# A change to a kernel

A Trainium2 kernel in raw Bass. Each change is traced through the code before it is run; then its result is given, and at the end why.

## The inputs

From the reference program:

~~~python
kernel_name = 'mk_vit_tower_d2_tok_img768_r4_dcd939'
~~~

The reference program's inputs, by name, type and shape:

~~~text
x: float32 [8, 3, 128, 128]
L0_tok_W: float32 [192, 768]
L0_tok_b: float32 [192]
L0_attn_w_inp: float32 [1, 192, 576]
L0_attn_b_inp: float32 [576]
L0_attn_w_out: float32 [1, 192, 192]
L0_attn_b_out: float32 [192]
L0_attn_omega: float32 [16, 16]
L0_ffn_Wg: float32 [192, 4]
L0_ffn_bg: float32 [4]
L0_ffn_Wge: float32 [4, 192, 8]
L0_ffn_bge: float32 [4, 8]
L0_ffn_W1: float32 [32, 192, 768]
L0_ffn_b1: float32 [32, 768]
L0_ffn_W2: float32 [32, 768, 192]
L0_ffn_b2: float32 [32, 192]
L1_attn_Wq: float32 [192, 192]
L1_attn_bq: float32 [192]
L1_attn_Wk: float32 [192, 192]
L1_attn_bk: float32 [192]
L1_attn_Wv: float32 [192, 192]
L1_attn_bv: float32 [192]
L1_attn_Wo: float32 [192, 192]
L1_attn_bo: float32 [192]
L1_ffn_gate_weight: float32 [8, 192]
L1_ffn_gate_bias: float32 [8]
L1_ffn_w1: float32 [8, 128, 192]
L1_ffn_w2: float32 [8, 192, 128]
L1_ffn_w3: float32 [8, 128, 192]
L1_ffn_sw1: float32 [128, 192]
L1_ffn_sw2: float32 [192, 128]
L1_ffn_sw3: float32 [128, 192]
~~~

## The kernel

This version passes the check below. Parts that the changes do not touch are left out, as marked.

~~~python
import math
from contextlib import ExitStack, nullcontext
import numpy as np
import concourse.bass as bass
from concourse import mybir
F32 = mybir.dt.float32
I32 = mybir.dt.int32
U32 = mybir.dt.uint32
F16 = mybir.dt.float16
ALU = mybir.AluOpType
ACT = mybir.ActivationFunctionType
X = mybir.AxisListType.X
P = 128
NIMG, NCH, IMG, PATCH = 8, 3, 128, 16
SIDE = IMG // PATCH
SEQ = SIDE * SIDE
TOK = NIMG * SEQ
NT = TOK // P
IPT = P // SEQ
D = 192
DA, DB = P, D - P
PD = NCH * PATCH * PATCH
KP = PD // P
H, HD = 12, 16
HPAD = 32
HG = P // HPAD
HB = H // HG
NPAIR = H // 2
VW = HD + 1
LN_EPS = 1e-5
RFM_EPS = 1e-6
G, EG = 4, 8
NE = G * EG
HID = 768
KH = HID // P
PICKS = 4
NOV = (TOK * PICKS) // P - 1
XW = D + DB
RING = 4
STEPS = 8
ROUNDS = NE // STEPS
OV_ROUNDS = -(-NOV // STEPS)
OVPAD = (OV_ROUNDS + 1) * STEPS
# ... lines 44 to 46 left out
N1 = E1 + 1
BIG = 1.0e30
BANK = 512
# ... lines 50 to 57 stand in the diff
def shape_constants():
    c = np.zeros((P, NCONST), np.float32)
    def put(name, a):
        c[:, CONST[name][0]:CONST[name][1]] = a
# ... lines 62 to 68 stand in the diff
    ang = pos.astype(np.float32)[:, None] * freq[None, :]
# ... lines 70 to 76 stand in the diff
    put("index", np.arange(NOV)[None, :])
    put("row", row[:, None])
    put("token", row[:, None] + P * np.arange(NT)[None, :] - TOK)
    put("y_row", row[:, None] + P * np.arange(NT)[None, :] - PICKS * TOK)
# ... lines 81 to 86 stand in the diff
    out[:, 0], out[0:DB, 1] = w[0:DA], w[DA:D]
    if twice:
        out[DB:P, 1] = w[DA:D]
    return out
def rows_of(v):
    return np.broadcast_to(v[None, :], (P, v.shape[0]))
def by_parity(v):
    return np.repeat(v.reshape(NPAIR, 2, HD).transpose(1, 0, 2).reshape(2, D // 2), SEQ, axis=0)
def packed(*parts):
    return np.ascontiguousarray(np.concatenate([np.asarray(a, np.float32).reshape(a.shape[0], -1) for a in parts], axis=1))
def laid_out(i):
    a = {}
    x = i["x"].reshape(NIMG, NCH, SIDE, PATCH, SIDE, PATCH).transpose(1, 3, 5, 0, 2, 4).reshape(KP, P, NT, P)
    a["patches"] = packed(x.transpose(1, 2, 0, 3))
    a["tok_w"] = packed(i["L0_tok_W"].T.reshape(KP, P, D).transpose(1, 0, 2))
# ... lines 102 to 110 stand in the diff
    b1T[:, :, 0:NE] = i["L0_ffn_b1"].reshape(NE, KH, P).transpose(2, 1, 0)
    wge = i["L0_ffn_Wge"].transpose(1, 0, 2).reshape(D, NE)
    a["route_in"] = packed(columns(np.concatenate([i["L0_ffn_Wg"], wge], axis=1), True), rows_of(i["L0_ffn_bg"]), rows_of(i["L0_ffn_bge"].reshape(NE)), b1T,
# ... lines 114 to 124 left out
def vit_tower(nc, dram, consts, out, dbg=None):
    es = ExitStack()
    with es:
        def sb(name, shape, dt=F32):
            return es.enter_context(nc.sbuf_tensor(name, shape, dt))
        def sem(name):
            return es.enter_context(nc.semaphore(name))
# ... lines 132 to 134 left out
        def const(name, rows=P, cols=None):
            a, b = CONST[name]
            return cst[0:rows, a:(b if cols is None else a + cols)]
# ... lines 138 to 142 left out
        def views(tile, *shapes):
            out, at = [], 0
            for shape in shapes:
                n = math.prod(shape)
                v = tile[:, at:at + n]
# ... lines 148 to 165 stand in the diff
        mv = sb("mv", [P, NT, 2])
# ... lines 167 to 176 stand in the diff
        turned = sb("turned", [P, NT, 2 * D])
        probs = sb("probs", [P, NT, H, SEQ])
        probsT = sb("probsT", [P, NT, NPAIR, P])
        patchesT = probsT[:, :, :, :].rearrange("p t j n -> p t (j n)").rearrange("p t (k n) -> p t k n", k=KP)
        rowmax = sb("rowmax", [P, NT, H])
        v_bd = sb("v_bd", [P, NIMG, NPAIR, 2 * VW])
        rden = sb("rden", [P, NT, H])
        att = sb("att", [P, NT, XW])
        attT = sb("attT", [P, NT, 2, P])
# ... lines 186 to 209 left out
        pick_g, pick_e = sb("pick_g", [P, 2, NT, G]), sb("pick_e", [P, 2, NT, NE])
        pick_gates = sb("pick_gates", [P, PICKS, NT, G])
        pick_w = sb("pick_w", [P, PICKS * NT])
# ... lines 213 to 219 stand in the diff
        hidden = turned[:, :, :].rearrange("p t n -> p (t n)").rearrange("p (b c n) -> p b c n", b=2, c=KH)
        after_probs = probs[:, :, :, :].rearrange("p t h k -> p (t h k)")
        y_back = qk_padT[:, :, :, :].rearrange("p t j n -> p t (j n)").rearrange("p t (k d) -> p t k d", k=PICKS)
# ... lines 223 to 227 left out
        silu = after_probs[:, 0:2 * TOK].rearrange("p (b n) -> p b n", b=2)
        gated = after_probs[:, 2 * TOK:4 * TOK].rearrange("p (b n) -> p b n", b=2)
# ... lines 230 to 244 stand in the diff
        probsT_mm, probsT_sb = sem("probsT_mm"), sem("probsT_sb")
        att_mm, att_ready, attT_mm, attT_sb, proj_mm = sem("att_mm"), sem("att_ready"), sem("attT_mm"), sem("attT_sb"), sem("proj_mm")
        route_dma, xn_dma = sem("route_dma"), sem("xn_dma")
        logits_mm, chosen_ready, counts_mm, count_col_mm = sem("logits_mm"), sem("chosen_ready"), sem("counts_mm"), sem("count_col_mm")
        tables_ready, onehot_ready, ids_mm, ids_sb = sem("tables_ready"), sem("onehot_ready"), sem("ids_mm"), sem("ids_sb")
        pool_may = sem("pool_may")
        gates_centred, gates_exp, comb_ready = sem("gates_centred"), sem("gates_exp"), sem("comb_ready")
        extra_col_ready, extra_at_mm, ov_onehot_ready, ov_mm, tile_info_ready = (
            sem("extra_col_ready"), sem("extra_at_mm"), sem("ov_onehot_ready"), sem("ov_mm"), sem("tile_info_ready"))
        b1T_sb = sem("b1T_sb")
        combT_mm, combT_sb, b2_mm, b2_added = sem("combT_mm"), sem("combT_sb"), sem("b2_mm"), sem("b2_added")
        w_dma, x_dma, y_dma = ([sem(f"{n}{u}") for u in range(RING)] for n in ("w_dma", "x_dma", "y_dma"))
        rowsT_mm, rowsT_sb, up_mm, gelu_done, down_mm, y_ready = (
            sem("rowsT_mm"), sem("rowsT_sb"), sem("up_mm"), sem("gelu_done"), sem("down_mm"), sem("y_ready"))
        y_back_dma = [sem(f"y_back_dma{t}") for t in range(NT)]
        ffn_dma = sem("ffn_dma")
        qk_biased, rope_cos_part = sem("qk_biased"), sem("rope_cos_part")
# ... lines 262 to 265 left out
        ident = const("ident")
# ... lines 267 to 292 left out
        def _(sp):
# ... lines 294 to 314 left out
            for u in range(RING):
                sp.wait_ge(y_dma[u], 16 * ((tiles + (NE + RING - 1 - u)) // RING))
# ... lines 317 to 322 left out
        @block.gpsimd
        def _(pool):
# ... lines 325 to 335 stand in the diff
            for a in range(2):
                if a == 1:
# ... lines 338 to 340 left out
                    h_round = 0
                for t in range(NT):
# ... lines 343 to 351 stand in the diff
                        if not (first and u < RING):
                            pool.wait_ge(rowsT_mm, tile - RING + 1)
                        pool.sem_inc(pool_may, 1)
                        pool.indirect_dma_start(out=x_rows[:, x_u, :], out_offset=None, in_=xn_rows,
                                                in_offset=bass.IndirectOffsetOnAxis(ap=row_ids[:, u % STEPS, 0:1], axis=0),
                                                bounds_check=TOK - 1, oob_is_err=False).then_inc(x_dma[x_u], 16)
                    def send(i, ov_round, first, tiles):
                        for u in range(STEPS):
                            with where_tile(pool, tiles, ov_round, u):
                                with where_tile(pool, tiles, ov_round, u + IDS_AHEAD):
                                    gather(i, u + IDS_AHEAD)
                                pool.wait_ge(y_ready, i * STEPS + u + 1)
                                pool.sem_inc(pool_may, 1)
# ... lines 365 to 370 stand in the diff
                    rounds(pool, send)
                else:
                    for t in range(NT):
                        pool.wait_ge(qk_biased, t + 1)
                        pool.tensor_tensor(fexp[:, t].rearrange("p h f -> p (h f)").rearrange("p (m n) -> p m n", m=2),
                                           turned[:, t].rearrange("p (m n) -> p m n", m=2),
                                           const("rope_cos").unsqueeze(1).to_broadcast([P, 2, D]), ALU.mult).then_inc(rope_cos_part, 1)
        @block.scalar
        def _(act):
# ... lines 380 to 382 left out
            def turned_tokens(r):
                act.wait_ge(moments, (r + 1) * NT)
# ... lines 385 to 416 stand in the diff
            act.activation(gates[:, 1, :], gates[:, 1, :], ACT.Exp).then_inc(gates_exp, 1)
            def gelus(i, ov_round, first, tiles):
                for u in range(STEPS):
                    tile = i * STEPS + u
                    if first and u == 1:
                        act.wait_ge(ov_mm, 1)
                        act.copy(b1T[:, :, NE:NE + NOV], ps[:, 7, 256:256 + KH * NOV].rearrange("p (c e) -> p c e", c=KH)).then_inc(b1T_sb, 1)
                        act.copy(tile_expert[0:1, 0:NOV], ps[0:1, 7, 384:384 + NOV]).then_inc(tile_info_ready, 1)
                    with where_tile(act, tiles, ov_round, u):
                        act.wait_ge(up_mm, tile + 1)
                        for c in range(KH):
                            last = act.activation(hidden[:, u % 2, c, :], ps[:, 2 + 2 * (u % 2) + c // 3, (c % 3) * P:(c % 3 + 1) * P], ACT.Gelu,
                                                  bias=b1T[:, c, bass.ds(tile, 1)])
# ... lines 430 to 451 left out
        def _(pe):
            pe.wait_ge(wtok_dma, 16)
            for t in range(NT):
                pe.wait_ge(x_in_dma[t], 16)
                for k in range(KP):
# ... lines 457 to 481 stand in the diff
                    if TURN_BANK[a][t] in TURN_BANK[a][:t]:
# ... lines 483 to 492 stand in the diff
                    if t == 1:
                        pe.wait_ge(qk_padT_sb, NT * a + NT)
                        pe.wait_ge(v_sb, 4 * (a + 1))
                    if t >= 2:
                        pe.wait_ge(scores_read, NT * a + t - 1)
                    for i in range(HG):
                        for j in range(HB):
                            for b in range(IPT):
                                rows, cols = slice(i * HPAD, i * HPAD + HD), slice(b * SEQ, (b + 1) * SEQ)
                                last = nc.tensor.matmul(ps[b * SEQ:(b + 1) * SEQ, 4 * (t % 2) + i, j * SEQ:(j + 1) * SEQ],
                                                        qk_padT[rows, t, j, cols], qk_padT[rows, t, HB + j, cols], start=True, stop=True)
                    last.then_inc(scores_mm, 1)
                for t in range(NT):
                    pe.wait_ge(scores_read, NT * a + (3 if t < 2 else 4))
                    if a == 1:
                        pe.wait_ge(probs_exp, t + 1)
                    for j in range(NPAIR):
                        last = nc.tensor.transpose(ps[:, 2 * t + j // 3, (j % 3) * P:(j % 3 + 1) * P],
                                                   probs[:, t, 2 * j:2 * j + 2, :].rearrange("p h k -> p (h k)"), ident)
# ... lines 512 to 550 stand in the diff
                pe.wait_ge(xnT_sb, NT + t + 1)
                nc.tensor.matmul(ps[:, t, 0:G + NE], xnT[:, 0, t * P:(t + 1) * P], wroute[:, 0, :], start=True, stop=False)
            for t in range(NT):
                rows = slice(t % 2 * DB, (t % 2 + 1) * DB)
# ... lines 555 to 558 left out
            nc.tensor.matmul(seen[:, 0:NT], const("before"), chosen[:, :, :], start=True, stop=False)
            nc.tensor.matmul(seen[:, NT], const("ones"), chosen[:, NT - 1, :], start=False, stop=False)
            for later in range(1, NT + 1):
                n = min(NT + 1 - later, NT - 1)
                last = nc.tensor.matmul(seen[:, later:later + n], const("ones"), chosen[:, 0:n, :], start=False, stop=(later == NT))
            last.then_inc(counts_mm, 1)
            for t in range(NT):
                last = nc.tensor.matmul(ps[0:NE, 6, 0:1], chosen[:, t, :], const("ones", P, 1), start=(t == 0), stop=(t == NT - 1))
# ... lines 567 to 582 left out
            def up_in(i, u):
# ... lines 584 to 590 left out
                for c in range(KH // 2):
                    for half in range(2):
                        rows = slice(half * DB, (half + 1) * DB)
# ... lines 594 to 609 left out
                            nc.tensor.matmul(ps[0:1, 7, 384:384 + NOV], const("row", NE), ov_onehot[:, :], start=True, stop=True).then_inc(ov_mm, 1)
# ... lines 611 to 628 left out
            nc.tensor.matmul(ps[0:NE, 6, 1:2], const("before", NE, NE), extra_col[:, :], start=True, stop=True).then_inc(extra_at_mm, 1)
# ... lines 630 to 658 left out
            for t in range(NT):
                rows = slice(t % 2 * DB, (t % 2 + 1) * DB)
                last = nc.tensor.matmul(gate_out(t), xnT[rows, 1, t * P:(t + 1) * P], gate_wT[rows, 1, :], start=False, stop=True, skip_group_check=True)
            last.then_inc(gate_mm, 1)
            def up1(n, u, first=False):
# ... lines 664 to 668 left out
                for m in range(2):
                    rows = slice(m * DB, (m + 1) * DB)
# ... lines 671 to 693 left out
        def _(dve):
            steps = [0]
            def step(ins):
                steps[0] += 1
                ins.then_inc(dve_step, 1)
                return steps[0]
            def after(n):
                dve.wait_ge(dve_step, n)
            def layer_norm(r):
# ... lines 703 to 709 stand in the diff
                after(step(dve.bn_stats(stats[:, t], h[:, t])))
                dve.bn_aggr(mv[:, t], stats[:, t]).then_inc(moments, 1)
            def values_out(a):
                for g in range(2):
                    dve.wait_ge(v_mm, 2 * a + g + 1)
                    for q in range(2):
# ... lines 716 to 734 stand in the diff
                    if a == 0:
                        after(step(dve.tensor_scalar(rden[:, t], o[:, :, HD], RFM_EPS * HD, None, ALU.add)))
                        after(step(dve.reciprocal(rden[:, t], rden[:, t])))
                    else:
                        after(step(dve.reciprocal(rden[:, t], o[:, :, HD])))
                    dve.tensor_tensor(att[:, t, 0:D].rearrange("p (h c) -> p h c", c=HD), o[:, :, 0:HD],
                                      rden[:, t].unsqueeze(2).to_broadcast([P, H, HD]), ALU.mult).then_inc(att_ready, 1)
                for t in range(NT):
                    dve.wait_ge(proj_mm, NT * a + t + 1)
                    dve.wait_ge(hb_ready, NT * a + t + 1)
                    dve.tensor_tensor(h[:, t], ps[:, 2 * t, 0:D], hb[:, t], ALU.add).then_inc(h_ready, 1)
# ... lines 746 to 753 stand in the diff
                token_moments(0, t)
# ... lines 755 to 771 stand in the diff
            lg = ps[:, 0:NT, 0:G + NE]
            step(dve.tensor_tensor(ggl[:, :, :], lg[:, :, 0:G], broute[:, 0:G].unsqueeze(1).to_broadcast([P, NT, G]), ALU.add))
            after(step(dve.tensor_tensor(gel[:, :, :].rearrange("p (t g) e -> p t (g e)", t=NT), lg[:, :, G:G + NE],
                                         broute[:, G:G + NE].unsqueeze(1).to_broadcast([P, NT, NE]), ALU.add)))
            def top2(jobs):
                def each(ins):
                    after([step(ins(*job)) for job in jobs][-1])
                for r in range(2):
                    src = (lambda v, rest: rest) if r else (lambda v, rest: v)
# ... lines 781 to 811 left out
            count, place = ps[:, 7, NT * NE:(NT + 1) * NE], ps[:, 7, 0:NT * NE].rearrange("p (t e) -> p t e", t=NT)
            after(step(dve.scalar_tensor_tensor(out=home_place[:, :, :], in0=place, scalar=1.0, in1=chosen[:, :, :], op0=ALU.add, op1=ALU.mult)))
            after(codes_done)
            def mark(i, step_, ov_round=None):
# ... lines 816 to 820 left out
                if is_overflow(ov_round, step_):
                    ins = dve.scalar_tensor_tensor(out=onehot[:, b], in0=ov_place[:, :, one].to_broadcast([P, NT, P]),
# ... lines 823 to 831 left out
                dve.tensor_tensor(row_ids[:, step_ % STEPS, :], ps[:, step_ % 2, 2 * P:2 * P + 2], const("no_row"), ALU.add).then_inc(ids_sb, 1)
# ... lines 833 to 851 left out
            after(step(dve.tensor_tensor_scan(extra_sum[:, :], const("ones", P, 1 + NE), extra[:, :], 0.0, ALU.mult, ALU.add)))
# ... lines 853 to 859 left out
            after(step(dve.tensor_scalar(ov_from[:, :], const("index", NE), extra_at[:, 0:1], None, ALU.is_ge)))
            dve.scalar_tensor_tensor(out=ov_onehot[:, :], in0=const("index", NE), scalar=extra_end[:, 0:1], in1=ov_from[:, :],
                                     op0=ALU.is_lt, op1=ALU.mult).then_inc(ov_onehot_ready, 1)
# ... lines 863 to 965 left out
            def add_expert(n, u):
                dve.wait_ge(down1_mm, n + 1)
                dve.wait_ge(summed, n)
                for t in range(NT):
                    ins = dve.scalar_tensor_tensor(out=h[:, t], in0=ps[:, 6 - 2 * u + t // 2, (t % 2) * D:(t % 2 + 1) * D],
                                                   scalar=cw[:, t, bass.ds(n - 1, 1)], in1=h[:, t], op0=ALU.mult, op1=ALU.add)
                ins.then_inc(summed, 1)
# ... lines 973 to 976 left out
            for g in range(2):
                hg = h[:, 2 * g:2 * g + 2, :]
                ins = dve.tensor_tensor(hg, ps[:, 6 + g, 0:2 * D].rearrange("p (t d) -> p t d", t=2), hg, ALU.add)
            ins.then_inc(summed, 1)
            gate_product(2, 0)
            add_expert(1, 1)
            with dve.Fori(1, N1 // 2) as i:
                gate_product(2 * i + 1, 1)
                add_expert(2 * i, 0)
                gate_product(2 * i + 2, 0)
# ... lines 987 to 993 stand in the diff
    from concourse.bass_utils import run_bass_kernel_spmd
    nc = bacc.Bacc("TRN2", target_bir_lowering=False, num_devices=1)
# ... lines 996 to 1002 left out
~~~

## The check

Each version is built for the chip and then run in the instruction-level simulator with its race detector on. The run must end, and the outputs must be finite and agree with the reference within bounds. A version can fail by a data race, a semaphore race, a deadlock, NaN or inf, wrong values, a read of memory that it has not written, or a refusal by the build. The simulator fills memory that was never written with NaN and refuses most reads of bytes that still belong to an earlier tile.

## Change 1, to the kernel above

~~~diff
--- before.py
+++ after.py
@@ -50,8 +50,8 @@
 CONST = {}
 _at = 0
 for _name, _w in (("ident", P), ("causal", SEQ), ("future", SEQ), ("rope_cos", D), ("rope_sin", D),
-                  ("before", P), ("headblock", P // HD), ("earlier", EG), ("place", P),
-                  ("ones", P), ("index", NOV), ("row", 1), ("token", NT), ("y_row", NT), ("no_row", 2), ("ov_first", OVPAD), ("ln_eps", 1)):
+                  ("before", P), ("earlier", EG), ("place", P),
+                  ("ones", P), ("index", NOV), ("row", 1), ("token", NT), ("y_row", NT), ("no_row", 2), ("ov_first", OVPAD), ("ln_eps", 1), ("rfm_eps", 1)):
     CONST[_name] = (_at, _at + _w)
     _at += _w
 NCONST = _at
@@ -62,7 +62,7 @@
     row = np.arange(P)
     pos = row % SEQ
     put("ident", np.eye(P))
-    put("causal", np.arange(SEQ)[None, :] <= pos[:, None])
+    put("causal", np.arange(SEQ)[None, :] >= pos[:, None])
     put("future", -BIG * (np.arange(SEQ)[None, :] > pos[:, None]))
     half = D // 2
     freq = (1.0 / (np.float32(10000.0) ** (np.arange(half, dtype=np.float32) * np.float32(2.0) / np.float32(D)))).astype(np.float32)
@@ -70,7 +70,6 @@
     put("rope_cos", np.repeat(np.cos(ang), 2, axis=1))
     put("rope_sin", np.stack([-np.sin(ang), np.sin(ang)], axis=2).reshape(P, D))
     put("before", row[:, None] < row[None, :])
-    put("headblock", (row[:, None] // HD == np.arange(P // HD)[None, :]) * float(HD) ** -0.25)
     put("earlier", EG - np.arange(EG)[None, :])
     put("place", 1 + np.arange(P)[None, :])
     put("ones", 1.0)
@@ -81,6 +80,7 @@
     put("no_row", np.array([TOK, PICKS * TOK])[None, :])
     put("ov_first", P * np.arange(OVPAD)[None, :])
     put("ln_eps", LN_EPS)
+    put("rfm_eps", RFM_EPS)
     return c
 def columns(w, twice=False):
     out = np.zeros((P, 2, w.shape[1]), np.float32)
@@ -102,9 +102,12 @@
     omega = np.zeros((P // HD, HD, P // HD, HD), np.float32)
     for n in range(P // HD):
         omega[n, :, n, :] = i["L0_attn_omega"].T
-    a["attn0_rows"] = packed(rows_of(i["L0_tok_b"]), i["L0_attn_b_inp"][0:2 * D].reshape(3, P).T, by_parity(i["L0_attn_b_inp"][2 * D:]),
-                             rows_of(i["L0_attn_b_out"]), omega.reshape(P, P))
-    a["attn0_w"] = packed(columns(i["L0_attn_w_inp"][0], True), columns(i["L0_attn_w_out"][0]))
+    a["attn0_rows"] = packed(rows_of(i["L0_tok_b"]), omega.reshape(P, P), rows_of(i["L0_attn_b_out"]))
+    w, b = i["L0_attn_w_inp"][0], i["L0_attn_b_inp"]
+    with_b = np.concatenate([w, b[None, :]])
+    wv = columns(w[:, 2 * D:])
+    wv[DB, 1] = b[2 * D:]
+    a["attn0_w"] = packed(with_b[:, 0:2 * D].T.reshape(3, P, D + 1).transpose(1, 0, 2), wv, columns(i["L0_attn_w_out"][0]))
     a["attn1_in"] = packed(columns(np.concatenate([i["L1_attn_Wq"], i["L1_attn_Wk"], i["L1_attn_Wv"]], axis=1), True), columns(i["L1_attn_Wo"]),
                            rows_of(i["L1_attn_bq"]), rows_of(i["L1_attn_bk"]), by_parity(i["L1_attn_bv"]), rows_of(i["L1_attn_bo"]))
     b1T = np.zeros((P, KH, NE + OVPAD), np.float32)
@@ -148,18 +151,19 @@
                 out.append(v.rearrange("p (a b) -> p a b", a=shape[0]) if len(shape) == 2 else v)
                 at += n
             return out
-        attn0_rows = sb("attn0_rows", [P, 2 * D + 3 + D // 2 + P])
-        attn0_w = sb("attn0_w", [P, 8 * D])
+        attn0_rows = sb("attn0_rows", [P, 2 * D + P])
+        attn0_w = sb("attn0_w", [P, 3 * (D + 1) + 4 * D])
         attn1_in = sb("attn1_in", [P, 8 * D + 3 * D + D // 2])
         route_in = sb("route_in", [P, 3 * (G + NE) + KH * (NE + OVPAD) + 3 * E1])
         expert_rows = sb("expert_rows", [NE, HID + D])
-        btok, bqk0, bv0, bo0, omega_raw = views(attn0_rows, (D,), (3,), (D // 2,), (D,), (P,))
-        wqkv0, wo0 = views(attn0_w, (2, 3 * D), (2, D))
+        btok, omega_raw, bo0 = views(attn0_rows, (D,), (P,), (D,))
+        wqkT0, wv0, wo0 = views(attn0_w, (3, D + 1), (2, D), (2, D))
         wqkv1, wo1, bqk1, bv1, bo1 = views(attn1_in, (2, 3 * D), (2, D), (2 * D,), (D // 2,), (D,))
         wroute, broute, b1T, gate_wT, gate_b = views(route_in, (2, G + NE), (G + NE,), (KH, NE + OVPAD), (2, E1), (E1,))
         b1_rows, b2_rows = expert_rows[:, 0:HID], expert_rows[:, HID:HID + D]
-        bv, wo, bo = [bv0, bv1], [wo0, wo1], [bo0, bo1]
-        omega_bd = sb("omega_bd", [P, P])
+        wo, bo = [wo0, wo1], [bo0, bo1]
+        omega_bd = sb("omega_bd", [P, P + P // HD])
+        w_feat = sb("w_feat", [P, 2, 2 * D + 2 * H])
         h = sb("h", [P, NT, D])
         hb = sb("hb", [P, NT, D])
         stats = sb("stats", [P, NT, 6])
@@ -167,10 +171,8 @@
         rstd = sb("rstd", [P, NT, 1])
         xn = sb("xn", [P, NT, XW])
         xnT = sb("xnT", [P, 2, TOK])
-        qkT0 = sb("qkT0", [P, 3, TOK])
         qk_pad = sb("qk_pad", [P, NT, 2 * H, HPAD])
         qk_padT = sb("qk_padT", [P, NT, 2 * HB, P])
-        fsum = sb("fsum", [P, NT, 2 * H])
         foff = sb("foff", [P, NT, 2 * H])
         fmax = sb("fmax", [P, NT, 1])
         fexp = sb("fexp", [P, NT, 2 * H, HD])
@@ -213,7 +215,7 @@
         expert_w = sb("expert_w", [P, RING, HID + HID // 2 + KH * D])
         w1, w1_tail = expert_w[:, :, 0:HID], expert_w[:, :, HID:HID + HID // 2]
         w2 = expert_w[:, :, HID + HID // 2:].rearrange("p u (c d) -> p u c d", c=KH)
-        x_rows = qkT0[:, :, :].rearrange("p c n -> p (c n)")[:, 0:RING * XW].rearrange("p (u n) -> p u n", u=RING)
+        x_rows = sb("x_rows", [P, RING, XW])
         after_exp = fexp[:, :, :, :].rearrange("p t h f -> p (t h f)")
         x_rowsT = after_exp[:, 0:4 * P].rearrange("p (b c n) -> p b c n", b=2, c=2)
         y_rows = after_exp[:, 4 * P:4 * P + RING * D].rearrange("p (u n) -> p u n", u=RING)
@@ -230,15 +232,15 @@
         ps = es.enter_context(nc.psum_tensor("ps", [P, 8, BANK], F32))
         x_in_dma = [sem(f"x_in_dma{t}") for t in range(NT)]
         wtok_dma, const_dma, attn0_rows_dma, attn0_dma, attn1_dma = sem("wtok_dma"), sem("const_dma"), sem("attn0_rows_dma"), sem("attn0_dma"), sem("attn1_dma")
-        pads_zeroed = sem("pads_zeroed")
+        pads_zeroed, rows_zeroed = sem("pads_zeroed"), sem("rows_zeroed")
         embed_mm = sem("embed_mm")
         h_ready, hb_ready = sem("h_ready"), sem("hb_ready")
         moments, deviation = sem("moments"), sem("deviation")
         xn_ready, xnT_mm, xnT_sb = sem("xn_ready"), sem("xnT_mm"), sem("xnT_sb")
-        omega_sb = sem("omega_sb")
-        qkT0_mm, qkT0_sb = sem("qkT0_mm"), sem("qkT0_sb")
+        omega_step, omega_sb = sem("omega_step"), sem("omega_sb")
+        w_feat_mm, w_feat_sb = sem("w_feat_mm"), sem("w_feat_sb")
         v_mm, v_sb = sem("v_mm"), sem("v_sb")
-        qk_mm, feat_centred, feat_exp, qk_pad_ready = sem("qk_mm"), sem("feat_centred"), sem("feat_exp"), sem("qk_pad_ready")
+        qk_mm, feat_centred, qk_pad_ready = sem("qk_mm"), sem("feat_centred"), sem("qk_pad_ready")
         rope_sum = sem("rope_sum")
         qk_padT_mm, qk_padT_sb = sem("qk_padT_mm"), sem("qk_padT_sb")
         scores_mm, scores_read, centred, probs_exp = sem("scores_mm"), sem("scores_read"), sem("centred"), sem("probs_exp")
@@ -325,11 +327,14 @@
             pool.memset(qk_pad[:, :, :, HD:HPAD], 0.0).then_inc(pads_zeroed, 1)
             pool.memset(v_bd[:, :, :, :], 0.0).then_inc(pads_zeroed, 1)
             pool.memset(att[:, :, D:XW], 0.0).then_inc(pads_zeroed, 1)
-            pool.wait_ge(pads_zeroed, 3)
+            pool.memset(xn[:, :, D + 1:XW], 0.0).then_inc(pads_zeroed, 1)
+            pool.memset(xn[:, :, D:D + 1], 1.0).then_inc(pads_zeroed, 1)
+            pool.wait_ge(pads_zeroed, 5)
             for par in range(2):
                 pool.memset(v_bd[par * SEQ:(par + 1) * SEQ, :, :, par * VW + HD:par * VW + HD + 1], 1.0).then_inc(pads_zeroed, 1)
-            pool.wait_ge(pads_zeroed, 5)
+            pool.wait_ge(pads_zeroed, PADS)
             pool.wait_ge(const_dma, 16)
+            pool.memset(x_rows[:, :, :], 0.0).then_inc(rows_zeroed, 1)
             pool.tensor_copy(place16[:, :], const("place")).then_inc(tables_ready, 1)
             pool.tensor_copy(row_codes[:, :, :, 0], const("token").unsqueeze(2).to_broadcast([P, NT, NE])).then_inc(tables_ready, 1)
             pool.wait_ge(attn0_rows_dma, 16)
@@ -343,9 +348,6 @@
                     pool.wait_ge(h_ready, h_round * NT + t + 1)
                     pool.tensor_tensor(hb[:, t], h[:, t], bo[a][:, :], ALU.add).then_inc(hb_ready, 1)
                 if a == 0:
-                    for t in range(NT):
-                        pool.wait_ge(feat_exp, t + 1)
-                        pool.tensor_scalar(qk_pad[:, t, :, 0:HD], fexp[:, t], RFM_EPS, 1.0, ALU.add, ALU.mult).then_inc(qk_pad_ready, 1)
                     def gather(i, u, first=False):
                         tile, x_u = i * STEPS + u, u % RING
                         pool.wait_ge(ids_sb, tile + 1)
@@ -365,6 +367,7 @@
                                 pool.indirect_dma_start(out=y_picks, out_offset=bass.IndirectOffsetOnAxis(ap=row_ids[:, u, 1:2], axis=0),
                                                         in_=y_rows[:, u % RING, :], in_offset=None,
                                                         bounds_check=PICKS * TOK - 1, oob_is_err=False).then_inc(y_dma[u % RING], 16)
+                    pool.wait_ge(rows_zeroed, 1)
                     pool.wait_ge(xn_dma, 16)
                     for u in range(IDS_AHEAD):
                         gather(0, u, True)
@@ -385,32 +388,56 @@
                 act.activation(rstd[:, :, 0], mv[:, :, 1], ACT.Sqrt, bias=const("ln_eps")).then_inc(deviation, 1)
                 for t in range(NT):
                     act.wait_ge(xnT_mm, r * NT + t + 1)
-                    act.copy(xnT[:, :, t * P:(t + 1) * P], ps[:, 2 * t + 1, 0:2 * P].rearrange("p (c n) -> p c n", c=2)).then_inc(xnT_sb, 1)
+                    act.copy(xnT[:, :, t * P:(t + 1) * P], ps[:, TOKENS_BANK[r > 0][t], 0:2 * P].rearrange("p (c n) -> p c n", c=2)).then_inc(xnT_sb, 1)
+            act.wait_ge(w_feat_mm, 1)
+            for c, rows in ((0, slice(0, P)), (1, slice(0, DB + 1))):
+                w = ps[rows, 4 + c, 0:3 * (P + P // HD)].rearrange("p (b n) -> p b n", b=3)
+                act.copy(w_feat[rows, c, 0:2 * D].rearrange("p (b n) -> p b n", b=3), w[:, :, 0:P]).then_inc(w_feat_sb, 1)
+                act.copy(w_feat[rows, c, 2 * D:].rearrange("p (b n) -> p b n", b=3), w[:, :, P:]).then_inc(w_feat_sb, 1)
             turned_tokens(0)
-            act.wait_ge(attn0_rows_dma, 16)
-            for c in range(3):
-                act.wait_ge(qkT0_mm, c + 1)
-                act.activation(qkT0[:, c, :], ps[:, c, :], ACT.Identity, bias=bqk0[:, c:c + 1]).then_inc(qkT0_sb, 1)
-            for t in range(NT):
+            def features(t):
                 act.wait_ge(feat_centred, t + 1)
-                act.activation(fexp[:, t].rearrange("p h f -> p (h f)"), turned[:, t], ACT.Exp).then_inc(feat_exp, 1)
+                act.activation(qk_pad[:, t, :, 0:HD], turned[:, t].rearrange("p (h f) -> p h f", f=HD), ACT.Exp).then_inc(qk_pad_ready, 1)
+            def features_turned(t):
+                act.wait_ge(qk_padT_mm, t + 1)
+                bank = TURN_BANK[0][t]
+                act.activation(qk_padT[:, t].rearrange("p (b j) n -> p b (j n)", b=2), ps[:, bank:bank + 2, 0:HB * P], ACT.Identity,
+                               bias=const("rfm_eps")).then_inc(qk_padT_sb, 1)
+            def values_out(a):
+                for g in range(2):
+                    act.wait_ge(v_mm, 2 * a + g + 1)
+                    for q in range(2):
+                        rows = slice(q * SEQ, (q + 1) * SEQ)
+                        act.copy(v_bd[rows, 4 * g:4 * g + 4, :, q * VW:q * VW + HD],
+                                 ps[rows, 6 + g, 0:2 * D].rearrange("p (b j d) -> p b j d", b=4, d=HD)).then_inc(v_sb, 1)
+            def attention_out(a):
+                for t in range(NT):
+                    act.wait_ge(attT_mm, NT * a + t + 1)
+                    act.copy(attT[:, t], ps[:, 2 * t + 1, 0:2 * P].rearrange("p (c n) -> p c n", c=2)).then_inc(attT_sb, 1)
+            act.wait_ge(pads_zeroed, PADS)
+            features(0)
+            features(1)
+            values_out(0)
+            features_turned(0)
+            features(2)
+            features_turned(1)
+            features(3)
+            features_turned(2)
+            features_turned(3)
+            attention_out(0)
             def attention(a):
                 for t in range(NT):
                     act.wait_ge(qk_padT_mm, NT * a + t + 1)
                     bank = TURN_BANK[a][t]
                     act.copy(qk_padT[:, t].rearrange("p (b j) n -> p b (j n)", b=2), ps[:, bank:bank + 2, 0:HB * P]).then_inc(qk_padT_sb, 1)
-                if a == 1:
-                    for t in range(NT):
-                        act.wait_ge(centred, t + 1)
-                        act.activation(probs[:, t].rearrange("p h k -> p (h k)"), probs[:, t].rearrange("p h k -> p (h k)"),
-                                       ACT.Exp, scale=float(HD) ** -0.5).then_inc(probs_exp, 1)
-                for t in range(NT):
-                    act.wait_ge(probsT_mm, NT * a + t + 1)
+                for t in range(NT):
+                    act.wait_ge(centred, t + 1)
+                    act.activation(probs[:, t].rearrange("p h k -> p (h k)"), probs[:, t].rearrange("p h k -> p (h k)"),
+                                   ACT.Exp, scale=float(HD) ** -0.5).then_inc(probs_exp, 1)
+                for t in range(NT):
+                    act.wait_ge(probsT_mm, t + 1)
                     act.copy(probsT[:, t].rearrange("p (b j) n -> p b (j n)", b=2), ps[:, 2 * t:2 * t + 2, 0:NPAIR // 2 * P]).then_inc(probsT_sb, 1)
-                for t in range(NT):
-                    act.wait_ge(attT_mm, NT * a + t + 1)
-                    act.copy(attT[:, t], ps[:, 2 * t + 1, 0:2 * P].rearrange("p (c n) -> p c n", c=2)).then_inc(attT_sb, 1)
-            attention(0)
+                attention_out(a)
             turned_tokens(1)
             act.wait_ge(route_dma, 32)
             act.wait_ge(gates_centred, 1)
@@ -457,25 +484,103 @@
                     last = nc.tensor.matmul(ps[:, t, 0:D], patchesT[:, t, k, :], wtokT[:, k, :],
                                             start=(k == 0), stop=(k == KP - 1))
                 last.then_inc(embed_mm, 1)
+            pe.wait_ge(attn0_dma, 16)
+            pe.wait_ge(omega_sb, 2)
+            for c, cols in ((0, slice(0, P)), (1, slice(P, D + 1))):
+                for b in range(3):
+                    last = nc.tensor.matmul(ps[0:cols.stop - cols.start, 4 + c, b * (P + P // HD):(b + 1) * (P + P // HD)],
+                                            wqkT0[:, b, cols], omega_bd[:, :], start=True, stop=True)
+            last.then_inc(w_feat_mm, 1)
             def turn_tokens(r):
                 for t in range(NT):
                     pe.wait_ge(xn_ready, r * NT + t + 1)
                     for c in range(2):
-                        last = nc.tensor.transpose(ps[:, 2 * t + 1, c * P:(c + 1) * P], xn[:, t, c * P:(c + 1) * P], ident)
+                        last = nc.tensor.transpose(ps[:, TOKENS_BANK[r > 0][t], c * P:(c + 1) * P], xn[:, t, c * P:(c + 1) * P], ident)
                     last.then_inc(xnT_mm, 1)
+            v_bank = {0: 6, 1: 7}
+            def values_dst(b, q):
+                return ps[q * SEQ:(q + 1) * SEQ, v_bank[b // 4], (b % 4) * (D // 2):(b % 4 + 1) * (D // 2)]
+            def values_main(w):
+                for b in range(NIMG):
+                    for q in range(2):
+                        nc.tensor.matmul(values_dst(b, q), xnT[:, 0, b * SEQ:(b + 1) * SEQ], w[:, 0, q], start=(b % 4 == 0), stop=False, skip_group_check=True)
+            def values_with_bias_row(wv):
+                w = wv.rearrange("p c (j q d) -> p c q j d", q=2, d=HD)
+                values_main(w)
+                rows = slice(0, DB + 1)
+                for b in range(NIMG):
+                    for q in range(2):
+                        last = nc.tensor.matmul(values_dst(b, q), xnT[rows, 1, b * SEQ:(b + 1) * SEQ], w[rows, 1, q], start=False, stop=True, skip_group_check=True)
+                last.then_inc(v_mm, 2)
             def values(wv):
                 w = wv.rearrange("p c (j q d) -> p c q j d", q=2, d=HD)
-                def dst(b, q):
-                    return ps[q * SEQ:(q + 1) * SEQ, 6 + b // 4, (b % 4) * (D // 2):(b % 4 + 1) * (D // 2)]
-                for b in range(NIMG):
-                    for q in range(2):
-                        nc.tensor.matmul(dst(b, q), xnT[:, 0, b * SEQ:(b + 1) * SEQ], w[:, 0, q], start=(b % 4 == 0), stop=False, skip_group_check=True)
+                values_main(w)
                 for k in range(NIMG // 2):
                     for b in (k, k + 4):
                         rows = slice(b // 4 * DB, (b // 4 + 1) * DB)
                         for q in range(2):
-                            last = nc.tensor.matmul(dst(b, q), xnT[rows, 1, b * SEQ:(b + 1) * SEQ], w[rows, 1, q], start=False, stop=True, skip_group_check=True)
+                            last = nc.tensor.matmul(values_dst(b, q), xnT[rows, 1, b * SEQ:(b + 1) * SEQ], w[rows, 1, q], start=False, stop=True, skip_group_check=True)
                 last.then_inc(v_mm, 2)
+            def attention_out(a):
+                for t in range(NT):
+                    pe.wait_ge(att_ready, NT * a + t + 1)
+                    for c in range(2):
+                        last = nc.tensor.transpose(ps[:, 2 * t + 1, c * P:(c + 1) * P], att[:, t, c * P:(c + 1) * P], ident)
+                    last.then_inc(attT_mm, 1)
+                for t in range(NT):
+                    pe.wait_ge(attT_sb, NT * a + t + 1)
+                    for c in range(2):
+                        last = nc.tensor.matmul(ps[:, 2 * t, 0:D], attT[:, t, c, :], wo[a][:, c, :], start=(c == 0), stop=(c == 1))
+                    last.then_inc(proj_mm, 1)
+            def turn_heads(a, t):
+                for j in range(2 * HB):
+                    last = nc.tensor.transpose(ps[:, TURN_BANK[a][t] + j // HB, (j % HB) * P:(j % HB + 1) * P],
+                                               qk_pad[:, t].rearrange("p h f -> p (h f)")[:, j * P:(j + 1) * P], ident)
+                last.then_inc(qk_padT_mm, 1)
+            def scores_by_key(t):
+                for j in range(HB):
+                    for b in range(IPT):
+                        for i in range(HG):
+                            rows, cols, half = slice(i * HPAD, i * HPAD + HD), slice(b * SEQ, (b + 1) * SEQ), slice(i % 2 * SEQ, (i % 2 + 1) * SEQ)
+                            last = nc.tensor.matmul(ps[half, 2 * t + i // 2, (j * IPT + b) * SEQ:(j * IPT + b + 1) * SEQ],
+                                                    qk_padT[rows, t, HB + j, cols], qk_padT[rows, t, j, cols], start=True, stop=True)
+                last.then_inc(scores_mm, 1)
+            def attention_0():
+                pe.wait_ge(w_feat_sb, 4)
+                rows = slice(0, DB + 1)
+                for t in range(NT):
+                    pe.wait_ge(xnT_sb, t + 1)
+                    nc.tensor.matmul(ps[:, t, 0:2 * D + 2 * H], xnT[:, 0, t * P:(t + 1) * P], w_feat[:, 0, :], start=True, stop=False)
+                    nc.tensor.matmul(ps[:, t, 0:2 * D + 2 * H], xnT[rows, 1, t * P:(t + 1) * P], w_feat[rows, 1, :], start=False, stop=True).then_inc(qk_mm, 1)
+                values_with_bias_row(wv0)
+                pe.wait_ge(qk_pad_ready, 1)
+                turn_heads(0, 0)
+                pe.wait_ge(qk_pad_ready, 2)
+                pe.wait_ge(v_sb, 4)
+                turn_heads(0, 1)
+                pe.wait_ge(qk_padT_sb, 1)
+                pe.wait_ge(feat_centred, 2)
+                scores_by_key(0)
+                pe.wait_ge(qk_pad_ready, 3)
+                turn_heads(0, 2)
+                pe.wait_ge(qk_pad_ready, 4)
+                pe.wait_ge(qk_padT_sb, 2)
+                turn_heads(0, 3)
+                scores_by_key(1)
+                pe.wait_ge(qk_padT_sb, 3)
+                scores_by_key(2)
+                pe.wait_ge(qk_padT_sb, 4)
+                scores_by_key(3)
+                for t in range(NT):
+                    pe.wait_ge(scores_read, t + 1)
+                    for b in range(IPT):
+                        for g in range(2):
+                            for j in range(HB):
+                                pair = 2 * j + g
+                                last = nc.tensor.matmul(ps[b * SEQ:(b + 1) * SEQ, 2 * t, pair * 2 * VW:(pair + 1) * 2 * VW],
+                                                        probsT[:, t, g * HB + j, b * SEQ:(b + 1) * SEQ], v_bd[:, IPT * t + b, pair, :], start=True, stop=True)
+                    last.then_inc(att_mm, 1)
+                attention_out(0)
             def attention(a):
                 for t in range(NT):
                     pe.wait_ge(qk_pad_ready, NT * a + t + 1)
@@ -483,10 +588,7 @@
                         pe.wait_ge(qk_padT_sb, NT * a + TURN_BANK[a].index(TURN_BANK[a][t]) + 1)
                     if a == 1 and t == 2:
                         pe.wait_ge(qk_biased, NT)
-                    for j in range(2 * HB):
-                        last = nc.tensor.transpose(ps[:, TURN_BANK[a][t] + j // HB, (j % HB) * P:(j % HB + 1) * P],
-                                                   qk_pad[:, t].rearrange("p h f -> p (h f)")[:, j * P:(j + 1) * P], ident)
-                    last.then_inc(qk_padT_mm, 1)
+                    turn_heads(a, t)
                 for t in range(NT):
                     if t == 0:
                         pe.wait_ge(qk_padT_sb, NT * a + (3 if a else NT))
@@ -512,39 +614,18 @@
                     last.then_inc(probsT_mm, 1)
                 pe.wait_ge(v_sb, 4 * (a + 1))
                 for t in range(NT):
-                    pe.wait_ge(probsT_sb, NT * a + t + 1)
+                    pe.wait_ge(probsT_sb, t + 1)
                     for b in range(IPT):
                         for j in range(NPAIR):
                             last = nc.tensor.matmul(ps[b * SEQ:(b + 1) * SEQ, 2 * t, j * 2 * VW:(j + 1) * 2 * VW],
                                                     probsT[:, t, j, b * SEQ:(b + 1) * SEQ], v_bd[:, IPT * t + b, j, :], start=True, stop=True)
                     last.then_inc(att_mm, 1)
-                for t in range(NT):
-                    pe.wait_ge(att_ready, NT * a + t + 1)
-                    for c in range(2):
-                        last = nc.tensor.transpose(ps[:, 2 * t + 1, c * P:(c + 1) * P], att[:, t, c * P:(c + 1) * P], ident)
-                    last.then_inc(attT_mm, 1)
-                for t in range(NT):
-                    pe.wait_ge(attT_sb, NT * a + t + 1)
-                    for c in range(2):
-                        last = nc.tensor.matmul(ps[:, 2 * t, 0:D], attT[:, t, c, :], wo[a][:, c, :], start=(c == 0), stop=(c == 1))
-                    last.then_inc(proj_mm, 1)
+                attention_out(a)
             pe.wait_ge(const_dma, 16)
+            pe.wait_ge(pads_zeroed, PADS)
+            pe.wait_ge(w_feat_sb, 4)
             turn_tokens(0)
-            pe.wait_ge(attn0_dma, 16)
-            pe.wait_ge(xnT_sb, NT)
-            for c in range(3):
-                nc.tensor.matmul(ps[:, c, :], wqkv0[:, 0, c * P:(c + 1) * P], xnT[:, 0, :], start=True, stop=False)
-            for c in range(3):
-                rows = slice(c % 2 * DB, (c % 2 + 1) * DB)
-                nc.tensor.matmul(ps[:, c, :], wqkv0[rows, 1, c * P:(c + 1) * P], xnT[rows, 1, :], start=False, stop=True).then_inc(qkT0_mm, 1)
-            pe.wait_ge(omega_sb, 1)
-            pe.wait_ge(qkT0_sb, 3)
-            for t in range(NT):
-                for c in range(3):
-                    last = nc.tensor.matmul(ps[:, t, c * P:(c + 1) * P], qkT0[:, c, t * P:(t + 1) * P], omega_bd[:, :], start=True, stop=True)
-                last.then_inc(qk_mm, 1)
-            values(wqkv0[:, :, 2 * D:3 * D])
-            attention(0)
+            attention_0()
             turn_tokens(1)
             pe.wait_ge(route_dma, 32)
             for t in range(NT):
@@ -703,7 +784,10 @@
                 dve.wait_ge(deviation, r + 1)
                 after(step(dve.reciprocal(rstd[:, :, 0], rstd[:, :, 0])))
                 for t in range(NT):
-                    dve.tensor_scalar(xn[:, t, 0:D], h[:, t], mv[:, t, 0:1], rstd[:, t], ALU.subtract, ALU.mult)
+                    ins = dve.tensor_scalar(xn[:, t, 0:D], h[:, t], mv[:, t, 0:1], rstd[:, t], ALU.subtract, ALU.mult)
+                    if r == 0:
+                        ins.then_inc(xn_ready, 1)
+                        continue
                     dve.tensor_scalar(xn[:, t, D:XW], h[:, t, DA:D], mv[:, t, 0:1], rstd[:, t], ALU.subtract, ALU.mult).then_inc(xn_ready, 1)
             def token_moments(r, t):
                 dve.wait_ge(h_ready, r * NT + t + 1)
@@ -716,19 +800,20 @@
                         rows = slice(q * SEQ, (q + 1) * SEQ)
                         dve.tensor_tensor(v_bd[rows, 4 * g:4 * g + 4, :, q * VW:q * VW + HD],
                                           ps[rows, 6 + g, 0:2 * D].rearrange("p (b j d) -> p b j d", b=4, d=HD),
-                                          bv[a][rows, :].rearrange("p (j d) -> p j d", d=HD).unsqueeze(1).to_broadcast([SEQ, 4, NPAIR, HD]),
+                                          bv1[rows, :].rearrange("p (j d) -> p j d", d=HD).unsqueeze(1).to_broadcast([SEQ, 4, NPAIR, HD]),
                                           ALU.add).then_inc(v_sb, 1)
             def attention(a):
                 for t in range(NT):
                     dve.wait_ge(scores_mm, NT * a + t + 1)
                     src = ps[:, 4 * (t % 2):4 * (t % 2) + 4, 0:HB * SEQ].rearrange("p i (j k) -> p i j k", j=HB)
                     dst = probs[:, t].rearrange("p (j i) k -> p i j k", i=HG)
-                    mask = const("future" if a else "causal").unsqueeze(1).unsqueeze(1).to_broadcast([P, HG, HB, SEQ])
-                    dve.tensor_tensor(dst, src, mask, ALU.add if a else ALU.mult).then_inc(scores_read, 1)
-                    if a == 1:
-                        dve.wait_ge(scores_read, NT * a + t + 1)
-                        after(step(dve.tensor_reduce(rowmax[:, t], probs[:, t], X, ALU.max)))
-                        dve.tensor_tensor(probs[:, t], probs[:, t], rowmax[:, t].unsqueeze(2).to_broadcast([P, H, SEQ]), ALU.subtract).then_inc(centred, 1)
+                    mask = const("future").unsqueeze(1).unsqueeze(1).to_broadcast([P, HG, HB, SEQ])
+                    dve.tensor_tensor(dst, src, mask, ALU.add).then_inc(scores_read, 1)
+                    dve.wait_ge(scores_read, NT * a + t + 1)
+                    after(step(dve.tensor_reduce(rowmax[:, t], probs[:, t], X, ALU.max)))
+                    dve.tensor_tensor(probs[:, t], probs[:, t], rowmax[:, t].unsqueeze(2).to_broadcast([P, H, SEQ]), ALU.subtract).then_inc(centred, 1)
+                attention_out(a)
+            def attention_out(a):
                 for t in range(NT):
                     dve.wait_ge(att_mm, NT * a + t + 1)
                     o = ps[:, 2 * t, 0:H * VW].rearrange("p (h c) -> p h c", c=VW)
@@ -746,8 +831,11 @@
                     token_moments(2 * a + 1, t)
             dve.wait_ge(const_dma, 16)
             dve.wait_ge(attn0_rows_dma, 16)
-            dve.tensor_tensor(omega_bd[:, :].rearrange("p (h f) -> p h f", f=HD), omega_raw.rearrange("p (h f) -> p h f", f=HD),
-                                   const("headblock").unsqueeze(2).to_broadcast([P, P // HD, HD]), ALU.mult).then_inc(omega_sb, 1)
+            dve.tensor_scalar(omega_bd[:, 0:P], omega_raw, float(HD) ** -0.25, None, ALU.mult).then_inc(omega_sb, 1)
+            dve.wait_ge(omega_sb, 1)
+            dve.tensor_reduce(omega_bd[:, P:], omega_bd[:, 0:P].rearrange("p (h f) -> p h f", f=HD), X, ALU.add).then_inc(omega_step, 1)
+            dve.wait_ge(omega_step, 1)
+            dve.tensor_scalar(omega_bd[:, P:], omega_bd[:, P:], 0.5, None, ALU.mult).then_inc(omega_sb, 1)
             for t in range(NT):
                 dve.wait_ge(embed_mm, t + 1)
                 dve.tensor_tensor(h[:, t], ps[:, t, 0:D], btok, ALU.add).then_inc(h_ready, 1)
@@ -755,17 +843,19 @@
             layer_norm(0)
             for t in range(NT):
                 dve.wait_ge(qk_mm, t + 1)
-                s = ps[:, t, 0:2 * D].rearrange("p (h f) -> p h f", f=HD)
-                step(dve.tensor_reduce(fsum[:, t], s, X, ALU.add))
+                s, half_sum = ps[:, t, 0:2 * D].rearrange("p (h f) -> p h f", f=HD), ps[:, t, 2 * D:2 * D + 2 * H]
                 step(dve.tensor_reduce(foff[:, t, 0:H], s[:, 0:H], X, ALU.max))
                 after(step(dve.tensor_reduce(fmax[:, t], ps[:, t, D:2 * D], X, ALU.max)))
-                step(dve.scalar_tensor_tensor(out=foff[:, t, 0:H], in0=fsum[:, t, 0:H], scalar=0.5, in1=foff[:, t, 0:H], op0=ALU.mult, op1=ALU.add))
-                after(step(dve.tensor_scalar(foff[:, t, H:2 * H], fsum[:, t, H:2 * H], 0.5, fmax[:, t], ALU.mult, ALU.add)))
+                step(dve.tensor_tensor(foff[:, t, 0:H], foff[:, t, 0:H], half_sum[:, 0:H], ALU.add))
+                after(step(dve.tensor_scalar(foff[:, t, H:2 * H], half_sum[:, H:2 * H], fmax[:, t], None, ALU.add)))
                 dve.tensor_tensor(turned[:, t].rearrange("p (h f) -> p h f", f=HD), s,
                                   foff[:, t].unsqueeze(2).to_broadcast([P, 2 * H, HD]), ALU.subtract).then_inc(feat_centred, 1)
-            dve.wait_ge(pads_zeroed, 5)
-            values_out(0)
-            attention(0)
+            for t in range(NT):
+                dve.wait_ge(scores_mm, t + 1)
+                dve.tensor_tensor(probsT[:, t].rearrange("p (g j) (b q) -> p g (j b) q", g=2, b=IPT),
+                                  ps[:, 2 * t:2 * t + 2, 0:HB * IPT * SEQ].rearrange("p g (m q) -> p g m q", q=SEQ),
+                                  const("causal").unsqueeze(1).unsqueeze(1).to_broadcast([P, 2, HB * IPT, SEQ]), ALU.mult).then_inc(scores_read, 1)
+            attention_out(0)
             layer_norm(1)
             dve.wait_ge(route_dma, 32)
             dve.wait_ge(logits_mm, 1)
@@ -987,7 +1077,9 @@
                 add_expert(2 * i + 1, 1)
             add_expert(N1 - 1, 0)
 TILE_INFO = 2
-TURN_BANK = ((4, 0, 4, 0), (4, 0, 2, 4))
+PADS = 7
+TURN_BANK = ((4, 6, 4, 6), (4, 0, 2, 4))
+TOKENS_BANK = ((4, 5, 6, 7), (1, 3, 5, 7))
 LAST_H = 4
 def kernel(**inputs):
     import concourse.bacc as bacc
~~~

### Trace

1. The diff, hunk by hunk.
 - Constants: `headblock` goes, `rfm_eps` is added, and `causal` becomes `>=`.
 - Host packing: `attn0_rows` and `attn0_w` are reordered. q/k weights are transposed with a bias column, and v gains a bias row.
 - SBUF: `qkT0` and `fsum` go. `w_feat` and an own `x_rows` come, and `omega_bd` grows by 8 columns.
 - Semaphores: `rows_zeroed`, `omega_step`, `w_feat_mm`, `w_feat_sb` replace `qkT0_mm`, `qkT0_sb`, `feat_exp`.
 - Pool: memsets of `xn` columns 192..255 and of `x_rows`; the feature step is dropped.
 - Act: `w_feat` copies, token turns from `TOKENS_BANK`, exp into `qk_pad`, eps bias at the head turn, v copies, no layer-0 `probsT` copy.
 - PE: `w_feat` in banks 4 and 5, new `attention_0`, scores with keys on partitions.
 - DVE: omega in three instructions, new offsets, mask straight into `probsT`.
 - Tables: `PADS = 7`, `TURN_BANK[0] = (4, 6, 4, 6)`, `TOKENS_BANK`.

2. Packing. `attn0_rows` is 192+128+192 = 512 = `2 * D + P`, and the view order btok, omega, bo matches. `attn0_w` is 3*193 + 2*192 + 2*192 = 1347, matching `3 * (D + 1) + 4 * D`. The DMA lines are left out; the widths agree.

3. Space. Removed: 6144 (`qkT0`) + 384 + 396 + 756 + 32 = 7712 bytes per partition. Added: 3264 (`w_feat`) + 4096 (`x_rows`) + 32 + 4 = 7396. The total shrinks.

4. Is omega right? The host fills only the diagonal 16x16 blocks, so scaling all by `HD ** -0.25` equals the old headblock product. DVE waits `omega_sb` 1 before the reduce, `omega_step` 1 before the in-place halving, and PE waits `omega_sb` 2. Each same-engine read after write has its wait, as the Trainium skill's VectorE page demands. Closed.

5. Does `w_feat` equal the old two stages? `wqkT0[:, b, cols]` has K = 128 outputs of block b and M = 128, then 65. The product with `omega_bd` is 136 columns; three fill 408 of 512. Act copies 3x128 to columns 0..383 and 3x8 to 384..407, so heads run b*8+h. For c=1 only rows 0..64 are written, and PE reads only `slice(0, DB + 1)`. No unwritten row is read.

6. The bias row: xn column 192 is 1.0 and becomes row 64 of `xnT[:, 1]`; the bias column is index 192 of `with_b`, row 64 of `w_feat[:, 1]`. `wv[DB, 1]` holds the v bias likewise; `columns` without `twice` leaves that row free. For r = 0 DVE skips columns 192..255, so the ones survive. For r = 1 it writes the duplicate there, after PE's reads reach it through the attention chain.

7. Are the pads counted? Three old memsets plus two on xn give 5, and two on `v_bd` give 7 = `PADS`. PE waits 7 before `turn_tokens(0)`, Act before `features(0)`. DVE lost its wait, but Act now writes `v_bd` in layer 0, and DVE's `att` columns 0..191 are disjoint from the pad. In layer 1 it follows `v_mm`. Closed.

8. Banks on PE up to the scores.
 - `w_feat` uses 4 and 5 while embed uses 0..3. `pe.wait_ge(w_feat_sb, 4)` precedes tokens in 4..7.
 - qk of t goes to bank t after `xnT_sb` t+1. That bank's embed data was read before `h_ready`.
 - Values go to 6 and 7 after `xnT_sb` 4. `start` at b = 0 and 4 for each half clears both halves; later groups find clear bits on disjoint columns.
 - Heads t=0 go to 4,5; t=1 to 6,7 after `v_sb` 4; t=2 to 4,5 after `qk_padT_sb` 1; t=3 to 6,7 after `qk_padT_sb` 2.

9. Banks of the scores: t uses 2t and 2t+1. For t=0, banks 0 and 1 were read by DVE, and `feat_centred` 2 covers both, earlier DVE reads being closed by `after`. For t=1, `qk_pad_ready` 4 implies `feat_centred` 4. For t=2 and 3, `qk_padT_sb` 3 and 4 free banks 4..7.

10. Do different row tiles meet in one bank? i=0 and i=1 both write bank 2t, from row groups 0 and 32, but `half` sends them to partitions 0..63 and 64..127. The PSUM page measures the collision for one bank and quadrant; each quadrant here sees one row tile. AWS's sentence on row tiles is wider, naming the bank alone, so a little doubt stays, but the column tiles differ too.

11. Layout. The score is out[key, query] at column (j*2+b)*64, head 4j+i. DVE's view `"p (g j) (b q) -> p g (j b) q"` merges strides 128 and 64 cleanly and stores at g*3+j, g = i//2. The mask is query n >= key pos. PE then uses pair = 2j+g, so heads 2*pair + half = 4j+2g+half = 4j+i, and `v_bd` keeps parity on the same half. The output column pair*34 matches `o`. Correct.

12. Features. The old value was exp + eps before the turn; now the bias adds eps after it. Pad rows 16..31 also get eps, but the scores read only rows i*32..i*32+15. `half_sum` replaces 0.5*fsum, for queries by addition to the max, for keys with `fmax` as pointer scalar. Each DVE instruction has one PSUM tensor input.

13. Deadlock? Act: features 0, 1, values, turned 0, features 2, turned 1, features 3, turned 2, turned 3. Turned 1 needs PE's turn 1, which needs `qk_pad_ready` 2 and `v_sb` 4, both earlier. PE's scores 0 need turned 0 and `feat_centred` 2. Turn 2 needs ready 3, turn 3 needs ready 4 and `qk_padT_sb` 2; Act supplies both before turned 2. DVE finishes its four offsets without needing scores. No cycle.

14. After the scores: att of t overwrites bank 2t after `scores_read` t+1; the turn in 2t+1 follows `att_ready`; proj in 2t follows `attT_sb`. Token turns for r=1 use 1,3,5,7 as before.

15. Counts into layer 1. `scores_mm`, `scores_read`, `qk_padT_sb`, `v_sb`, `qk_pad_ready` still reach 4 in layer 0. `probsT_mm` and `probsT_sb` now start in layer 1, and their waits became `t + 1`. `centred` and `probs_exp` were layer-1 only already.

16. Lost initialisation? `x_rows` no longer inherits data for rows a bounded gather skips, but Pool zeroes it and waits `rows_zeroed` 1 before the first gather. `fexp` and `probs` are no longer written in layer 0's attention. The printed views, `x_rowsT`, `y_rows`, `silu`, `gated`, look like produced-then-read buffers; lines 223 to 227 and most producers are left out.

17. No fault follows from the printed lines. The riskiest new access is the reuse of banks 0 to 7 across features, turned heads and key-major scores, closed by `pe.wait_ge(feat_centred, 2)` and the `qk_pad_ready`, `v_sb` and `qk_padT_sb` waits. The remaining doubt is the row tiles of step 10 and the unseen aliases of step 16. The forecast is a pass.

Verdict before the run: it passes the check (chance of passing: 85 in 100).

### Result

The version passed the check. It also gave the right result on a Trainium2 chip.

## Why change 1 passed

A near version produced NaN or inf:

~~~text
NonfiniteError: ps has 13568 nan elements, 41.40625%
~~~

From that version to this one:

~~~diff
--- before.py
+++ after.py
@@ -233,5 +233,5 @@
         x_in_dma = [sem(f"x_in_dma{t}") for t in range(NT)]
         wtok_dma, const_dma, attn0_rows_dma, attn0_dma, attn1_dma = sem("wtok_dma"), sem("const_dma"), sem("attn0_rows_dma"), sem("attn0_dma"), sem("attn1_dma")
-        pads_zeroed = sem("pads_zeroed")
+        pads_zeroed, rows_zeroed = sem("pads_zeroed"), sem("rows_zeroed")
         embed_mm = sem("embed_mm")
         h_ready, hb_ready = sem("h_ready"), sem("hb_ready")
@@ -335,4 +335,5 @@
             pool.wait_ge(pads_zeroed, PADS)
             pool.wait_ge(const_dma, 16)
+            pool.memset(x_rows[:, :, :], 0.0).then_inc(rows_zeroed, 1)
             pool.tensor_copy(place16[:, :], const("place")).then_inc(tables_ready, 1)
             pool.tensor_copy(row_codes[:, :, :, 0], const("token").unsqueeze(2).to_broadcast([P, NT, NE])).then_inc(tables_ready, 1)
@@ -367,4 +368,5 @@
                                                         in_=y_rows[:, u % RING, :], in_offset=None,
                                                         bounds_check=PICKS * TOK - 1, oob_is_err=False).then_inc(y_dma[u % RING], 16)
+                    pool.wait_ge(rows_zeroed, 1)
                     pool.wait_ge(xn_dma, 16)
                     for u in range(IDS_AHEAD):
~~~

`x_rows` used to be a view of `qkT0`. The old layer 0 filled all of `qkT0` with finite values: `act.activation(qkT0[:, c, :], ...)` ran for all three c. That protected the passing kernel.

The change gives it its own buffer, `sb("x_rows", [P, RING, XW])`, which nothing but the new memset is sure to fill completely. `gather` uses `bounds_check=TOK - 1, oob_is_err=False`. An empty slot's row id is `no_row`, whose first value is `TOK`, so the gather leaves that row alone.

`pool.memset(x_rows[:, :, :], 0.0).then_inc(rows_zeroed, 1)` supplies the bytes. `pool.wait_ge(rows_zeroed, 1)` orders them before the first gather.

The near version differs only in lacking the semaphore, memset and wait, and it ended with NaN in `ps`. The message names no instruction. Its numbers give 13568 / 0.4140625 = 32768 = 128 x 256, the size of a turned `x_rows` tile. 13568 / 128 is 106 columns, likely 53 unfilled rows in two chunks.

The rule is the checker's: memory never written holds NaN. Skipping out-of-range rows comes from the code. On a chip the near version is not run. Its skipped rows would hold old bytes, and the sends for empty slots are bounded too, so harm there is not shown.

The trace in hindsight. The forecast was right. Step 16 decided it: "Pool zeroes it and waits `rows_zeroed` 1 before the first gather" names the lines that the near version lacks. It did not follow an unfilled row to NaN in `ps`, and step 17 ranked the bank reuse as riskier.

The recounts hold: 7712 and 7396 bytes, 1347 and 408 columns, `PADS` 7, and head 4j+i.

The result settles step 10's doubt about row tiles, since the chip run was also right, and step 16's unseen aliases as far as this run reaches. Step 2 left the DMA lines open, and step 16 rested partly on lines 223 to 227, which are left out.

To carry over. When a buffer stops aliasing one that was fully written and is filled by a gather that skips out-of-range rows, check that something writes every row first, and that a wait orders that write before the gather.
